# A change to a kernel

A Trainium2 kernel in raw Bass. Each change is traced through the code before it is run; then its result is given, and at the end why.

## The inputs

The reference program's inputs, by name, type and shape:

~~~text
x: float32 [1250, 512]
src: int32 [40000]
dst: int32 [40000]
edge_attr_32: float32 [40000, 32]
edge_attr_4: float32 [40000, 4]
L0_gnn_W_pre0: float32 [128, 128]
L0_gnn_b_pre0: float32 [128]
L0_gnn_W_pre1: float32 [128, 128]
L0_gnn_W_nd0: float32 [128, 128]
L0_gnn_b_nd0: float32 [128]
L0_gnn_W_nd1: float32 [128, 128]
L0_gnn_W_g1: float32 [256, 256]
L0_gnn_b_g1: float32 [256]
L0_gnn_W_g2: float32 [256, 256]
L0_gnn_b_g2: float32 [256]
L0_gnn_W_f1: float32 [32, 32]
L0_gnn_W_f2: float32 [32, 512]
L0_gnn_W_s1: float32 [384, 32]
L0_gnn_W_s2: float32 [32, 512]
L0_gnn_W_o0: float32 [128, 128]
L0_gnn_b_o0: float32 [128]
L0_gnn_W_o1: float32 [128, 128]
L0_ffn_router_w: float32 [8, 512]
L0_ffn_router_b: float32 [8]
L0_ffn_fc1_w: float32 [8, 2048, 512]
L0_ffn_fc1_b: float32 [8, 2048]
L0_ffn_fc2_w: float32 [8, 512, 1024]
L0_ffn_fc2_b: float32 [8, 512]
~~~

## The kernel

This version passes the check below. Parts that the changes do not touch are left out, as marked.

~~~python
import math
from contextlib import ExitStack
import numpy as np
import concourse.bass as bass
from concourse import mybir
F32 = mybir.dt.float32
F32R = mybir.dt.float32r
F16 = mybir.dt.float16
BF16 = mybir.dt.bfloat16
I32 = mybir.dt.int32
ALU = mybir.AluOpType
ACT = mybir.ActivationFunctionType
AXIS = mybir.AxisListType
N, D, E = 1250, 512, 40000
MUL = 128
G = 10
NG = N // G
EP = 125
EC = E // EP
# ... lines 20 to 22 left out
A_ID, B_ID, SH, ATTR = 32, 33, 34, 0
HID = 32
ROW = 3 * MUL + 4 * MUL
# ... lines 26 to 28 left out
NEXP = 8
FF = 1024
EPS = 1e-5
TILE = 256
TILE_BITS = 8
CHUNK = 3 * D + 2
UNITS = (2 * N - NEXP) // 128 + NEXP
SMALLS = NEXP - 1
BIGS = (UNITS - SMALLS) // 2
TILES = BIGS + SMALLS
SLOTS = BIGS * TILE + SMALLS * 128
ORDER = (0, 1, 10, 2, 11, 3, 12, 4, 5, 13, 6, 14, 7, 15, 8, 9, 16)
def wait(eng, sem, value):
    if isinstance(value, int) and value <= 0:
        return
    eng.wait_ge(sem, value)
def prepare(nc, a, keep, scratch):
    CB = 4
    RB = 8
    LEAD = 3
    BATCHES = EC // CB
    FRONT = 2
    NODE = ((3, 2, 2), (3, 2, 2), (3, 2, 2), (3, 2, 2), (3, 2, 2), (2, 2, 2), (2, 2, 2), (2, 2, 1), (2, 1, 1), (2, 1, 1))
    HALF = EC // 2
    with ExitStack() as ctx:
        def sb(name, shape, dt=F32):
            return ctx.enter_context(nc.sbuf_tensor(name, shape, dt))
        def ps(name, shape, dt=F32):
            return ctx.enter_context(nc.psum_tensor(name, shape, dt))
        def sem(name):
            return ctx.enter_context(nc.semaphore(name))
# ... lines 60 to 63 left out
        rank = sb("rank", [EP, G, EC])
        pos_i = sb("pos_i", [EP, EC], I32)
        part_i = sb("part_i", [EP, 2, EC], I32)
        part = sb("part", [EP, 2, EC])
# ... lines 68 to 70 left out
        iota_slot = sb("iota_slot", [EP, 128], BF16)
        in_tile = [sb(f"in_tile{k}", [EP, TILES_E], BF16) for k in range(RB * CB)]
        in_slot = [sb(f"in_slot{k}", [EP, CB, 128], BF16) for k in range(RB)]
        off_slot = sb("off_slot", [EP, CB, 128], BF16)
        small = sb("small", [EP, 5, G])
        cnt_i = sb("cnt_i", [EP, 2, G], I32)
        step_no = sb("step_no", [1, STEPS])
        step_f = sb("step_f", [1, STEPS])
        tri = sb("tri", [EP, EP])
        onesq = sb("onesq", [EP, EP])
        stats = sb("stats", [NG, G, 6])
        mv = sb("mv", [NG, G, 2])
        std = sb("std", [NG, G])
        std1 = sb("std1", [NG, G])
        rstd = sb("rstd", [NG, G])
# ... lines 86 to 96 left out
        ones_row = sb("ones_row", [1, NG])
# ... lines 98 to 139 left out
        xT_ps = sem("xT_ps")
# ... lines 141 to 214 left out
            def link(ins):
                done[0] += 1
                ins.then_inc(dve_step, 1)
                dve.wait_ge(dve_step, done[0])
# ... lines 219 to 262 left out
                dve.tensor_scalar(keep["acc"][:, t, :], keep["x"][:, t, :], mv[:, t, 0:1], rstd[:, t:t + 1],
                                  ALU.subtract, ALU.mult).then_inc(xn_ready, 1)
# ... lines 265 to 474 left out
def edges(nc, a, keep, scratch):
    U, V, R = 5, 6, 10
    with ExitStack() as ctx:
        def sb(name, shape, dt=F32):
            return ctx.enter_context(nc.sbuf_tensor(name, shape, dt))
        def ps(name, shape, dt=F32):
            return ctx.enter_context(nc.psum_tensor(name, shape, dt))
        def sem(name):
            return ctx.enter_context(nc.semaphore(name))
        rec = [sb(f"rec{k}", [128, 2, 2 * HID]) for k in range(R)]
        oh = [sb(f"oh{k}", [128, 2, NG]) for k in range(R)]
        rows = [sb(f"rows{k}", [128, 2, ROW]) for k in range(V)]
# ... lines 487 to 518 left out
        S = {n: sem(n) for n in names.split()}
# ... lines 520 to 535 left out
            def body(s):
                if exists(s + 5):
                    tables(s + 5)
            iterations(body)
        @block.gpsimd
        def _(pool):
# ... lines 542 to 552 left out
            def gather(s):
                k = s % V
                pool.wait_ge(rec_landed[s % U], 32 * (s // U + 1))
                wait(pool, S["u_ready"], s - V + 1)
                wait(pool, S["term_ready"], 6 * (s - V + 1))
                for t in range(2):
                    pool.indirect_dma_start(
                        out=rows[k][:, t, :], out_offset=None, in_=scratch["rows"],
                        in_offset=bass.IndirectOffsetOnAxis(ap=rec[s % R][:, t, B_ID:B_ID + 1].bitcast(I32), axis=0)
                    ).then_inc(rows_landed[k], 16)
# ... lines 563 to 569 left out
            def body(s):
                vectors(s, 0)
                vectors(s, 1)
                if exists(s + 5):
                    gather(s + 5)
                if exists(s + 9):
                    records(s + 9)
# ... lines 577 to 586 left out
        def _(dve):
# ... lines 588 to 656 left out
            def body(s):
# ... lines 658 to 678 left out
        def _(act):
# ... lines 680 to 694 left out
            def filters(s, t):
# ... lines 696 to 699 left out
                act.activation(fs[:, t, 0:2 * MUL], ps_f[:, 0:2 * MUL], ACT.Copy,
                               scale=rec[c][:, t, SH:SH + 1]).then_inc(S["fs_ready"], 1)
                act.activation(fs[:, t, 2 * MUL:4 * MUL], ps_f[:, 2 * MUL:4 * MUL], ACT.Copy).then_inc(S["fs_ready"], 1)
            def terms(s, t):
# ... lines 704 to 706 left out
                for m in range(3):
                    act.activation(term[s % 2][:, m, t, :], rows[k][:, t, (4 + m) * MUL:(5 + m) * MUL], ACT.Copy,
                                   scale=rec[c][:, t, SH + 1 + m:SH + 2 + m]).then_inc(S["term_ready"], 1)
# ... lines 710 to 719 left out
            def onehots(s):
# ... lines 721 to 724 left out
                for t in range(2):
                    act.activation(off[:, t:t + 1, :], keep["iota"][:, bass.ds(g, 1), :], ACT.Square, scale=-1.0,
                                   bias=rec[c][:, t, A_ID:A_ID + 1]).then_inc(S["off_ready"], 1)
# ... lines 728 to 730 left out
            def body(s):
# ... lines 732 to 750 left out
        def _(pe):
            def transposes(s):
                c = s % R
                pe.wait_ge(rec_landed[s % U], 32 * (s // U + 1))
                pe.wait_ge(S["oh_ready"], s + 1)
                wait(pe, S["recT_ready"], s)
                for t in range(2):
                    pe.transpose(ps_tr[0:NG, 1 + t, :], oh[c][:, t, :], keep["ident"][:, :])
                pe.transpose(ps_tr[0:3 * HID, 0, :], rec[c][:, :, :].rearrange("p t k -> p (t k)")[:, 0:3 * HID],
                             keep["ident"][:, :]).then_inc(S["tr_done"], 1)
# ... lines 761 to 802 left out
            def sums(s, t):
                c = s % R
                if t == 0:
                    wait(pe, S["acc_done"], s)
                    pe.wait_ge(S["w4_ready"], s + 1)
                pe.wait_ge(S["out1_done"], 2 * s + t + 1)
                pe.matmul(ps_sum[:, :], oh[c][:, t, :], feat[:, t, 0:4 * MUL], start=(t == 0), stop=False)
                pe.matmul(ps_sum[:, 0:MUL], oh[c][:, t, :], w4[:, t, :], start=False, stop=(t == 1)
                          ).then_inc(S["tile_summed"], 1)
            def body(s):
# ... lines 813 to 830 left out
            iterations(body)
def ffn(nc, a, keep, scratch, out):
# ... lines 833 to 844 stand in the diff
        def ps(name, shape, dt=F32):
            return ctx.enter_context(nc.psum_tensor(name, shape, dt))
# ... lines 847 to 905 stand in the diff
                             (bo0[:, :], a["L0_gnn_b_o0"].rearrange("(c p) -> c p", c=1)),
# ... lines 907 to 922 stand in the diff
            pool.iota(big_row[:, BIGS:TILES + 1], [[TILE, (SMALLS + 1) // 2], [0, 2]], base=TILE * BIGS,
# ... lines 924 to 941 stand in the diff
            def link(ins):
# ... lines 943 to 994 stand in the diff
            dve.tensor_tensor(gap[:, 0, :], top[:, :, 1], top[:, :, 0], ALU.subtract).then_inc(S["gap_ready"], 1)
            for t in range(G):
# ... lines 997 to 1003 stand in the diff
            link(ins)
            for e in range(NEXP):
                ins = dve.tensor_tensor_scan(rank[:, e, :], hit[:, e, :], zeros[:, :], 0.0, ALU.add, ALU.add)
            link(ins)
# ... lines 1008 to 1017 stand in the diff
            link(dve.tensor_copy(small[:, 1:3, :], cnt_i[:, 1:3, :]))
# ... lines 1019 to 1026 stand in the diff
            dve.tensor_scalar(small[:, 0, :], small[:, 0, :], -1.0, float(SLOTS - 128), ALU.mult, ALU.add)
            link(dve.tensor_tensor(odd[:, :, :], rank[:, :, :], by_expert(8), ALU.is_gt))
            dve.tensor_tensor(odd[:, :, :], odd[:, :, :], by_expert(0), ALU.mult)
            link(dve.tensor_tensor(rank[:, :, :], rank[:, :, :], by_expert(7), ALU.add))
            link(dve.tensor_tensor(rank[:, :, :], rank[:, :, :], odd[:, :, :], ALU.add))
# ... lines 1032 to 1040 stand in the diff
            dve.tensor_tensor(reach[:, :, :], *reached(big_row[:, 0:TILES], 5, TILES))
            dve.tensor_tensor(reach_odd[:, :, :], *reached(odd_row[:, :], 6, SMALLS))
            link(dve.tensor_scalar(by_odd[:, 1, :], odd_row[:, :], small[0:1, 4, NEXP - 1:NEXP], None, ALU.is_lt))
            dve.tensor_reduce(by_pair[:, :], reach[:, :, :], AXIS.X, ALU.add)
            link(dve.tensor_reduce(by_odd[:, 0, :], reach_odd[:, :, :], AXIS.X, ALU.add))
# ... lines 1046 to 1121 stand in the diff
    with ExitStack() as ctx:
        def sb(name, shape, dt=F32):
            return ctx.enter_context(nc.sbuf_tensor(name, shape, dt))
        def ps(name, shape, dt=F32):
# ... lines 1126 to 1135 stand in the diff
        b2_in = [sb(f"b2_in{i}", [2, D]) for i in range(U)]
        b2c = sb("b2c", [2, D], F32R)
        b2 = [sb(f"b2_{i}", [2, D], F32R) for i in range(U)]
# ... lines 1139 to 1141 left out
        ones2 = sb("ones2", [2, 128], F32R)
        gate = sb("gate", [128, 2, TILE])
# ... lines 1144 to 1167 stand in the diff
        @block.sync
# ... lines 1169 to 1201 stand in the diff
                s, f, _ = chunk(s, f)
                if split(s):
                    act.wait_ge(raw_in[f], 16 * s + 16)
                    act.activation(w1[f % 4][:, HI, :], raw[f][:, 0:2 * D], ACT.Copy).then_inc(S["w1_hi"], 1)
            def w2_hi(s, f):
                s, f, _ = chunk(s, f)
                if split(s):
                    act.activation(w2[f][:, HI, :], raw[f][:, 2 * D:3 * D], ACT.Copy).then_inc(S["w2_hi"], 1)
            def tokens(s, k):
                for j in range(SIZE[s]):
                    act.wait_ge(S["xT_ps"], UNIT[s] + j + 1)
                    if LARGE[s]:
                        act.activation(xT[LARGES[s] % U][:, HI, :, j * 128:(j + 1) * 128], ps_x[j][:, :, :], ACT.Copy
                                       ).then_inc(S["xT_hi"], 1)
# ... lines 1216 to 1233 stand in the diff
                    act.wait_ge(S["h_ps"], n + 1)
                    wait(act, S["a_ready"], n - 1)
                    t = 128 * SIZE[s]
                    act.activation(gate[:, f % 2, 0:t], ps_h[f % 4][:, 0, 0:t], ACT.Silu,
                                   bias=raw[f][:, 3 * D:3 * D + 1]).then_inc(S["gate_ready"], 1)
                    w1_hi(s, f + LAG)
                    if LARGE[s]:
                        act.wait_ge(S["a_ready"], n + 1)
                        act.activation(act_a[f % 4][:, HI, :], act_f[:, f % 2, :], ACT.Copy).then_inc(S["a_hi"], 1)
                    if f == LAG - 1 and has(s - 1):
                        results(s - 1)
                    w2_hi(s, f + LAG)
                    if f == 5 and has(s + 1):
                        tokens(s + 1, (k + 1) % U)
            act.wait_ge(S["set3"], 5)
            act.activation(ones2[:, :], ones_f[:, :], ACT.Copy).then_inc(S["ones_ready"], 1)
            tokens(0, 0)
            for f in range(LAG):
                w1_hi(0, f)
                w2_hi(0, f)
# ... lines 1254 to 1260 stand in the diff
            dve.memset(sign[:, :], -1.0).then_inc(S["set3"], 1)
            dve.memset(ones_f[:, :], 1.0).then_inc(S["set3"], 1)
# ... lines 1263 to 1285 left out
            def body(s, k):
                for f in range(FC):
# ... lines 1288 to 1291 left out
                    dve.scalar_tensor_tensor(product, ps_h[f % 4][:, 1, 0:t], raw[f][:, 3 * D + 1:3 * D + 2],
                                             gate[:, f % 2, 0:t], ALU.add, ALU.mult).then_inc(S["a_ready"], 1)
                    if LARGE[s]:
                        dve.wait_ge(S["a_hi"], LARGES[s] * FC + f + 1)
                        dve.tensor_tensor(act_a[f % 4][:, LO, :], act_f[:, f % 2, :],
                                          act_a[f % 4][:, HI, :].bitcast(F32), ALU.subtract).then_inc(S["a_split"], 1)
# ... lines 1298 to 1301 left out
            for f in range(LAG):
# ... lines 1303 to 1320 stand in the diff
                    for c in range(4):
                        ins = pe.transpose(ps_x[j][:, c, :], xs[:, j, c * 128:(c + 1) * 128], keep["ident"][:, :])
                    ins.then_inc(S["xT_ps"], 1)
            def up(s, k, f):
                n = s * FC + f
                if LARGE[s]:
                    pe.wait_ge(S["xT_ready"], 2 * LARGES[s] + 2)
                    pe.wait_ge(S["w1_ready"], LARGES[s] * FC + f + 1)
                else:
                    pe.wait_ge(S["x32_ready"], LITTLE[s] + 1)
                    pe.wait_ge(raw_in[f], 16 * s + 16)
# ... lines 1332 to 1366 left out
            def body(s, k):
                for f in range(FC):
                    up(s, k, f)
                    down(s, f - LAG)
                    if f == 4 and has(s + 1):
                        transposes(s + 1)
# ... lines 1373 to 1381 left out
def program(nc, a, out):
    with ExitStack() as ctx:
# ... lines 1384 to 1391 stand in the diff
        sb("ident", [128, 128])
        sb("half", [128, 1])
        with ExitStack() as gnn:
            ctx_, ctx = ctx, gnn
            sb("iota", [128, G, NG])
# ... lines 1397 to 1404 left out
            ctx = ctx_
        ffn(nc, a, keep, scratch, out)
def kernel(**inputs):
# ... lines 1408 to 1426 left out
    fc = FF // 128
# ... lines 1428 to 1431 left out
    i["b2"] = np.ascontiguousarray(np.stack([i["L0_ffn_fc2_b"]] * 2, axis=1))
# ... lines 1433 to 1438 stand in the diff
~~~

## The check

Each version is built for the chip and then run in the instruction-level simulator with its race detector on. The run must end, and the outputs must be finite and agree with the reference within bounds. A version can fail by a data race, a semaphore race, a deadlock, NaN or inf, wrong values, a read of memory that it has not written, or a refusal by the build. The simulator fills memory that was never written with NaN and refuses most reads of bytes that still belong to an earlier tile.

## Change 1, to the kernel above

~~~diff
--- before.py
+++ after.py
@@ -833,12 +833,17 @@
     with ExitStack() as ctx:
         def sb(name, shape, dt=F32):
             return ctx.enter_context(nc.sbuf_tensor(name, shape, dt))
-        plan = {"weight": sb("weight", [NG, 2, G]),
-                "slot": sb("slot", [NG, 2, G], I32),
-                "tile_expert": sb("tile_expert", [1, TILES], I32)}
-        route(nc, a, keep, scratch, plan)
+        fc = FF // 128
+        plan = {"weight": sb("weight", [128, UNITS]),
+                "token": sb("token", [128, UNITS], I32),
+                "tile_expert": sb("tile_expert", [1, TILES], I32),
+                "raw": [sb(f"raw{i}", [128, CHUNK]) for i in range(fc)],
+                "raw_in": [ctx.enter_context(nc.semaphore(f"raw_in{i}")) for i in range(fc)],
+                "xs": sb("xs_tile", [128, 2, D]),
+                "xs_in": ctx.enter_context(nc.semaphore("xs_in"))}
+        route(nc, a, keep, scratch, plan, out)
         experts(nc, a, keep, scratch, plan, out)
-def route(nc, a, keep, scratch, plan):
+def route(nc, a, keep, scratch, plan, out):
     with ExitStack() as ctx:
         def sb(name, shape, dt=F32):
             return ctx.enter_context(nc.sbuf_tensor(name, shape, dt))
@@ -847,59 +852,64 @@
         wo0 = sb("wo0", [128, MUL])
         wo1 = sb("wo1", [128, MUL])
         bo0 = sb("bo0", [1, MUL])
-        ones_row = sb("ones_row2", [1, NG])
+        ones = sb("ones2r", [128, NG])
         rw = sb("rw_s", [128, 4, NEXP])
         rb = sb("rb_s", [1, NEXP])
         eps_t = sb("eps_t2", [NG, 1])
         tri = sb("tri2", [NG, NG])
-        onesq = sb("onesq2", [NG, NG])
+        zeros = sb("zeros2", [NG, 2 * G])
+        zero_rows = sb("zero_rows", [128, D])
         big_row = sb("big_row", [1, TILES + 1])
         odd_row = sb("odd_row", [1, SMALLS])
+        iota_slot = sb("iota_place", [NG, 128])
+        iota_unit = sb("iota_unit", [NG, UNITS])
+        number = sb("number", [NG, 2, G])
+        spare = sb("spare", [128, 1])
         reach = sb("reach", [1, TILES, NEXP - 1])
         reach_odd = sb("reach_odd", [1, SMALLS, NEXP - 1])
         by_pair = sb("by_pair", [1, TILES])
         by_odd = sb("by_odd", [1, 4, SMALLS])
-        s1 = [sb(f"s1_{k}", [NG, D]) for k in range(2)]
         accT = [sb(f"accT{k}", [128, 4, NG]) for k in range(2)]
-        x3 = sb("x3", [NG, G, D])
+        x2T = [sb(f"x2T{k}", [128, 4, NG]) for k in range(2)]
+        router = sb("router", [NG, 2, NEXP])
         stats = sb("stats2", [NG, G, 6])
         mv = sb("mv2", [NG, G, 2])
-        mean = sb("mean2", [NG, G])
         std = sb("std2", [NG, G])
         rstd = sb("rstd2", [NG, G])
-        x3s = [sb(f"x3s{k}", [NG, D]) for k in range(2)]
-        x3Ts = [sb(f"x3Ts{k}", [128, 4, NG]) for k in range(2)]
+        shift = sb("shift2", [NG, G])
+        offset = sb("offset", [NG, G, NEXP])
         logit = sb("logit", [NG, G, NEXP])
         top = sb("top", [NG, G, 8])
         topi = sb("topi", [NG, G, 8], mybir.dt.uint32)
         choice = sb("choice", [NG, 2, G])
         gap = sb("gap", [NG, 3, G])
+        weight = sb("weight2", [NG, 2, G])
         hit = sb("hit", [NG, NEXP, 2 * G])
         odd = sb("odd", [NG, NEXP, 2 * G])
         rank = sb("rank2", [NG, NEXP, 2 * G])
         small = sb("small2", [NG, 9, NEXP])
-        zeros = sb("zeros2", [NG, 2 * G])
-        zero_slots = sb("zero_slots", [128, 3 * D])
         cnt_i = sb("cnt_i2", [NG, 3, NEXP], I32)
-        pos = sb("pos2", [NG, 2 * G])
+        pos_i = sb("pos_i2", [NG, 2 * G], I32)
+        part_i = sb("part_i2", [NG, 2, 2 * G], I32)
+        part = sb("part2", [NG, 2, 2 * G])
+        in_slot = sb("slot_hot2", [NG, 2 * G, 128])
+        in_unit = sb("unit_hot2", [NG, 2 * G, UNITS])
+        entry = sb("entry", [NG, 2 * G, 2, UNITS])
+        none = sb("none", [128, UNITS])
         ps_T = [ps(f"ps_T{k}", [128, 4, NG]) for k in range(2)]
         ps_o = [ps(f"ps_o{k}", [NG, 4, MUL]) for k in range(2)]
-        ps_l = [ps(f"ps_l{k}", [NG, NEXP]) for k in range(2)]
-        ps_cnt = ps("ps_cnt", [NG, 2, NEXP])
-        names = ("params_in zeros_set2 filled2 set2 tri_set dve2_step s1_ready accT_ps accT_ready o_ps x2_ready var2 std2_done x3s_ready "
-                 "x3_done x3T_ps x3T_ready l_ps l_ready gap_ready exp2_ready totals2 prefixed2 slots_ready sent")
+        ps_X = [ps(f"ps_X{k}", [128, 4, NG]) for k in range(2)]
+        ps_l = ps("ps_l", [NG, G, NEXP])
+        ps_c = ps("ps_c", [128, 4, NEXP])
+        ps_table = ps_T[0][:, :, :].rearrange("p c n -> p (c n)")[:, 0:2 * UNITS].rearrange("p (i u) -> p i u", i=2)
+        names = ("params_in set2 tri_set dve2_step accT_ps accT_ready o_ps x2_ready x2T_ps x2T_ready l_ps router_ps router_set "
+                 "var2 std2_done norm2_ready x3_ready out_set gap_ready exp2_ready totals2 prefixed2 planned slots_hot "
+                 "entries_ready table_ps tokens_ready")
         S = {n: ctx.enter_context(nc.semaphore(n)) for n in names.split()}
         block = ctx.enter_context(nc.Block())
-        def has(t):
-            return not isinstance(t, int) or t < G
-        def groups(eng, body):
-            for t in range(2):
-                body(t, t)
-            with eng.Fori(1, G // 2 - 1) as r:
-                for k in range(2):
-                    body(r * 2 + k, k)
-            for t in range(G - 2, G):
-                body(t, t % 2)
+        CONSTS = 11
+        def token_rows(table, t):
+            return [(slice(0, 112), table[t * NG:t * NG + 112, :]), (slice(112, NG), table[t * NG + 112:(t + 1) * NG, :])]
         @block.sync
         def _(sp):
             for dst, src in ((wo0[:, :], a["L0_gnn_W_o0"]), (wo1[:, :], a["L0_gnn_W_o1"]),
@@ -907,16 +917,27 @@
                              (rw[:, :, :], a["rw"].rearrange("(c p) e -> p c e", p=128)),
                              (rb[:, :], a["L0_ffn_router_b"].rearrange("(c p) -> c p", c=1))):
                 sp.dma_start(dst, src).then_inc(S["params_in"], 16)
-            sp.wait_ge(S["zeros_set2"], 1)
-            slots = scratch["x_slots"].rearrange("(k p f) d -> k p (f d)", p=128, f=3)
-            for i in range(SLOTS // 384):
-                sp.dma_start(slots[i], zero_slots[:, :]).then_inc(S["filled2"], 16)
+            sp.wait_ge(S["set2"], CONSTS)
+            sp.dma_start(scratch["x3"][N:N + 128, :], zero_rows[:, :]).then_inc(S["out_set"], 16)
+            sp.dma_start(out[N:N + 128, :], zero_rows[:, :]).then_inc(S["out_set"], 16)
+            for t in range(G):
+                sp.wait_ge(S["x2_ready"], 2 * t + 2)
+                for p, rows in token_rows(out, t):
+                    sp.dma_start(rows, keep["x"][p, t, :]).then_inc(S["out_set"], 16)
+            for t in range(G):
+                sp.wait_ge(S["x3_ready"], t + 1)
+                for p, rows in token_rows(scratch["x3"], t):
+                    sp.dma_start(rows, keep["acc"][p, t, :]).then_inc(S["out_set"], 16)
+            sp.wait_ge(S["planned"], 1)
+            e = sp.value_load(plan["tile_expert"][0:1, ORDER[0]:ORDER[0] + 1], min_val=0, max_val=NEXP - 1)
+            for f in range(FF // 128):
+                sp.dma_start(plan["raw"][f][:, :], a["wc"][bass.ds(e, 1), f:f + 1].rearrange("e f p w -> p (e f w)")
+                             ).then_inc(plan["raw_in"][f], 16)
         @block.gpsimd
         def _(pool):
-            pool.memset(zero_slots[:, :], 0.0).then_inc(S["zeros_set2"], 1)
-            pool.memset(ones_row[:, :], 1.0).then_inc(S["set2"], 1)
+            pool.memset(zero_rows[:, :], 0.0).then_inc(S["set2"], 1)
+            pool.memset(ones[:, :], 1.0).then_inc(S["set2"], 1)
             pool.memset(eps_t[:, :], EPS).then_inc(S["set2"], 1)
-            pool.memset(onesq[:, :], 1.0).then_inc(S["set2"], 1)
             pool.memset(zeros[:, :], 0.0).then_inc(S["set2"], 1)
             pool.iota(big_row[:, 0:BIGS], [[TILE, BIGS]], base=0, channel_multiplier=0,
                       allow_small_or_imprecise_dtypes=True).then_inc(S["set2"], 1)
@@ -924,18 +945,23 @@
                       channel_multiplier=0, allow_small_or_imprecise_dtypes=True).then_inc(S["set2"], 1)
             pool.iota(odd_row[:, :], [[-128, SMALLS]], base=128 * (SMALLS - 1), channel_multiplier=0,
                       allow_small_or_imprecise_dtypes=True).then_inc(S["set2"], 1)
-            pool.wait_ge(S["set2"], 7)
-            pool.affine_select(out=tri[:, :], in_=onesq[:, :], compare_op=ALU.is_ge,
+            pool.iota(iota_slot[:, :], [[1, 128]], base=0, channel_multiplier=0,
+                      allow_small_or_imprecise_dtypes=True).then_inc(S["set2"], 1)
+            pool.iota(iota_unit[:, :], [[1, UNITS]], base=0, channel_multiplier=0,
+                      allow_small_or_imprecise_dtypes=True).then_inc(S["set2"], 1)
+            pool.iota(number[:, :, :].rearrange("p i g -> p (i g)"), [[0, 2], [NG, G]], base=1, channel_multiplier=1,
+                      allow_small_or_imprecise_dtypes=True).then_inc(S["set2"], 1)
+            pool.iota(spare[:, :], [[0, 1]], base=N + 1, channel_multiplier=1,
+                      allow_small_or_imprecise_dtypes=True).then_inc(S["set2"], 1)
+            pool.wait_ge(S["set2"], CONSTS)
+            pool.affine_select(out=tri[:, :], in_=ones[0:NG, :], compare_op=ALU.is_ge,
                                fill=0.0, base=-1, pattern=[[1, NG]], channel_multiplier=-1).then_inc(S["tri_set"], 1)
-            pool.wait_ge(S["filled2"], 16 * (SLOTS // 384))
-            pool.wait_ge(S["x3_done"], G)
-            pool.wait_ge(S["slots_ready"], 1)
-            for i in range(2):
-                for t in range(G):
-                    pool.indirect_dma_start(
-                        out=scratch["x_slots"], out_offset=bass.IndirectOffsetOnAxis(ap=plan["slot"][:, i, t:t + 1], axis=0),
-                        in_=x3[:, t, :], in_offset=None).then_inc(S["sent"], 16)
-            pool.wait_ge(S["sent"], 16 * 2 * G)
+            pool.wait_ge(S["out_set"], 16 * (2 + 4 * G))
+            pool.wait_ge(S["tokens_ready"], 1)
+            for j in range(2):
+                pool.indirect_dma_start(
+                    out=plan["xs"][:, j, :], out_offset=None, in_=scratch["x3"],
+                    in_offset=bass.IndirectOffsetOnAxis(ap=plan["token"][:, j:j + 1], axis=0)).then_inc(plan["xs_in"], 16)
         @block.vector
         def _(dve):
             done = [0]
@@ -943,52 +969,32 @@
                 done[0] += 1
                 ins.then_inc(S["dve2_step"], 1)
                 dve.wait_ge(S["dve2_step"], done[0])
-            def sums(t, k):
-                wait(dve, S["accT_ps"], t - 1)
-                dve.tensor_scalar(s1[k][:, :].unsqueeze(1), keep["acc"][:, bass.ds(t, 1), :], 1.0, None, ALU.mult
-                                  ).then_inc(S["s1_ready"], 1)
-            def linear(t, k):
-                wait(dve, S["x2_ready"], 2 * t)
-                if has(t + 2):
-                    sums(t + 2, k)
-                if not isinstance(t, int) or t > 0:
-                    dve.bn_stats(stats[:, bass.ds(t - 1, 1), :].rearrange("p g s -> p (g s)"),
-                                 keep["x"][:, bass.ds(t - 1, 1), :].rearrange("p g d -> p (g d)"))
-                x_t = keep["x"][:, bass.ds(t, 1), :]
+            def statistics(t):
+                dve.wait_ge(S["x2_ready"], 2 * t + 2)
+                return dve.bn_stats(stats[:, t, :], keep["x"][:, t, :])
+            for t in range(G):
+                x_t = keep["x"][:, t, :]
                 dve.wait_ge(S["o_ps"], t + 1)
-                dve.tensor_tensor(x_t[:, :, 0:MUL], ps_o[k][:, 0:1, :], x_t[:, :, 0:MUL], ALU.add).then_inc(S["x2_ready"], 1)
-                x_v = x_t[:, :, MUL:D].rearrange("p g (u m) -> p (g m) u", m=3)
-                dve.tensor_tensor(x_v, ps_o[k][:, 1:4, :], x_v, ALU.add).then_inc(S["x2_ready"], 1)
-            sums(0, 0)
-            sums(1, 1)
-            groups(dve, linear)
-            dve.wait_ge(S["x2_ready"], 2 * G)
-            link(dve.bn_stats(stats[:, G - 1, :], keep["x"][:, G - 1, :]))
+                dve.tensor_tensor(x_t[:, MUL:D].rearrange("p (u m) -> p m u", m=3), ps_o[t % 2][:, 1:4, :],
+                                  x_t[:, MUL:D].rearrange("p (u m) -> p m u", m=3), ALU.add).then_inc(S["x2_ready"], 1)
+                dve.tensor_tensor(x_t[:, 0:MUL], ps_o[t % 2][:, 0, :], x_t[:, 0:MUL], ALU.add).then_inc(S["x2_ready"], 1)
+                if t > 0:
+                    statistics(t - 1)
+            link(statistics(G - 1))
             for t in range(G):
                 ins = dve.bn_aggr(mv[:, t, :], stats[:, t, :])
             ins.then_inc(S["var2"], 1)
             dve.wait_ge(S["var2"], 1)
-            link(dve.tensor_copy(mean[:, :], mv[:, :, 0]))
+            dve.wait_ge(S["router_set"], 1)
+            link(dve.tensor_tensor(offset[:, :, :], mv[:, :, 0:1].to_broadcast([NG, G, NEXP]),
+                                   router[:, 0:1, :].to_broadcast([NG, G, NEXP]), ALU.mult))
+            dve.wait_ge(S["l_ps"], G)
+            dve.tensor_tensor(logit[:, :, :], ps_l[:, :, :], offset[:, :, :], ALU.subtract)
             dve.wait_ge(S["std2_done"], 1)
             link(dve.reciprocal(rstd[:, :], std[:, :]))
-            def normed(t, k):
-                wait(dve, S["x3T_ps"], t - 1)
-                wait(dve, S["x3_done"], t - 1)
-                dve.tensor_scalar(x3s[k][:, :].unsqueeze(1), keep["x"][:, bass.ds(t, 1), :], mean[:, bass.ds(t, 1)],
-                                  rstd[:, bass.ds(t, 1)], ALU.subtract, ALU.mult).then_inc(S["x3s_ready"], 1)
-            def router(t, k):
-                dve.wait_ge(S["x3s_ready"], t + 1)
-                dve.tensor_scalar(x3[:, bass.ds(t, 1), :], x3s[k][:, :].unsqueeze(1), 1.0, None, ALU.mult
-                                  ).then_inc(S["x3_done"], 1)
-                if has(t + 2):
-                    normed(t + 2, k)
-                dve.wait_ge(S["l_ps"], t + 1)
-                dve.tensor_scalar(logit[:, bass.ds(t, 1), :], ps_l[k][:, :].unsqueeze(1), 1.0, None, ALU.mult
-                                  ).then_inc(S["l_ready"], 1)
-            normed(0, 0)
-            normed(1, 1)
-            groups(dve, router)
-            dve.wait_ge(S["l_ready"], G)
+            dve.scalar_tensor_tensor(shift[:, :], mv[:, :, 0], -1.0, rstd[:, :], ALU.mult, ALU.mult).then_inc(S["norm2_ready"], 1)
+            link(dve.tensor_tensor(logit[:, :, :], logit[:, :, :], rstd[:, :].unsqueeze(2).to_broadcast([NG, G, NEXP]), ALU.mult))
+            link(dve.tensor_tensor(logit[:, :, :], logit[:, :, :], router[:, 1:2, :].to_broadcast([NG, G, NEXP]), ALU.add))
             for t in range(G):
                 ins = dve.max(top[:, t, :], logit[:, t, :])
             link(ins)
@@ -997,7 +1003,7 @@
                 ins = dve.max_index(topi[:, t, :], top[:, t, :], logit[:, t, :])
             link(ins)
             link(dve.tensor_copy(choice[:, :, :], topi[:, :, 0:2].rearrange("p g i -> p i g")))
-            dve.wait_ge(S["set2"], 7)
+            dve.wait_ge(S["set2"], CONSTS)
             chosen = choice[:, :, :].rearrange("p i g -> p (i g)")
             for e in range(NEXP):
                 ins = dve.tensor_scalar(hit[:, e, :], chosen, float(e), None, ALU.is_equal)
@@ -1008,10 +1014,10 @@
             dve.tensor_copy(small[:, 0, :], rank[:, :, 2 * G - 1]).then_inc(S["totals2"], 1)
             dve.wait_ge(S["exp2_ready"], 1)
             link(dve.tensor_scalar(gap[:, 2, :], gap[:, 1, :], 1.0, None, ALU.add))
-            link(dve.reciprocal(plan["weight"][:, 0, :], gap[:, 2, :]))
-            link(dve.tensor_tensor(plan["weight"][:, 1, :], gap[:, 1, :], plan["weight"][:, 0, :], ALU.mult))
+            link(dve.reciprocal(weight[:, 0, :], gap[:, 2, :]))
+            link(dve.tensor_tensor(weight[:, 1, :], gap[:, 1, :], weight[:, 0, :], ALU.mult))
             dve.wait_ge(S["prefixed2"], 1)
-            link(dve.tensor_scalar(cnt_i[:, 0, :], ps_cnt[:, 1, :], 127.0, None, ALU.add))
+            link(dve.tensor_scalar(cnt_i[:, 0, :], ps_c[0:NG, 3, :], 127.0, None, ALU.add))
             dve.tensor_scalar(cnt_i[:, 1, :], cnt_i[:, 0, :], TILE_BITS, TILE_BITS,
                               ALU.logical_shift_right, ALU.logical_shift_left)
             link(dve.tensor_scalar(cnt_i[:, 2, :], cnt_i[:, 0, :], 128, None, ALU.bitwise_and))
@@ -1019,8 +1025,8 @@
             dve.tensor_tensor_scan(small[:, 3, :], small[:, 1, :], zeros[:, 0:NEXP], 0.0, ALU.add, ALU.add)
             link(dve.tensor_tensor_scan(small[:, 4, :], small[:, 2, :], zeros[:, 0:NEXP], 0.0, ALU.add, ALU.add))
             link(dve.tensor_tensor(small[:, 5:7, :], small[:, 3:5, :], small[:, 1:3, :], ALU.subtract))
-            dve.scalar_tensor_tensor(small[:, 7, :], ps_cnt[:, 0, :], -1.0, small[:, 5, :], ALU.add, ALU.add)
-            dve.scalar_tensor_tensor(small[:, 8, :], ps_cnt[:, 0, :], -1.0, small[:, 1, :], ALU.mult, ALU.add)
+            dve.scalar_tensor_tensor(small[:, 7, :], ps_c[0:NG, 2, :], -1.0, small[:, 5, :], ALU.add, ALU.add)
+            dve.scalar_tensor_tensor(small[:, 8, :], ps_c[0:NG, 2, :], -1.0, small[:, 1, :], ALU.mult, ALU.add)
             link(dve.tensor_tensor(small[:, 0, :], small[:, 3, :], small[:, 6, :], ALU.add))
             def by_expert(k):
                 return small[:, k, :].unsqueeze(2).to_broadcast([NG, NEXP, 2 * G])
@@ -1032,9 +1038,22 @@
             link(dve.tensor_tensor(rank[:, :, :], rank[:, :, :], hit[:, :, :], ALU.mult))
             link(dve.tensor_tensor(rank[:, 0:4, :], rank[:, 0:4, :], rank[:, 4:8, :], ALU.add))
             link(dve.tensor_tensor(rank[:, 0:2, :], rank[:, 0:2, :], rank[:, 2:4, :], ALU.add))
-            link(dve.tensor_tensor(pos[:, :], rank[:, 0, :], rank[:, 1, :], ALU.add))
-            dve.tensor_copy(plan["slot"][:, :, :], pos[:, :].rearrange("p (i g) -> p i g", i=2)
-                            ).then_inc(S["slots_ready"], 1)
+            link(dve.tensor_tensor(pos_i[:, :], rank[:, 0, :], rank[:, 1, :], ALU.add))
+            dve.tensor_scalar(part_i[:, 0, :], pos_i[:, :], 127, None, ALU.bitwise_and)
+            link(dve.tensor_scalar(part_i[:, 1, :], pos_i[:, :], 7, None, ALU.logical_shift_right))
+            link(dve.tensor_copy(part[:, :, :], part_i[:, :, :]))
+            def slots(first):
+                return dve.tensor_tensor(in_slot[:, first:first + G, :],
+                                         iota_slot[:, :].unsqueeze(1).to_broadcast([NG, G, 128]),
+                                         part[:, 0, first:first + G].unsqueeze(2).to_broadcast([NG, G, 128]), ALU.is_equal)
+            def spread(values):
+                return values.rearrange("p i g -> p (i g)").unsqueeze(2).to_broadcast([NG, 2 * G, UNITS])
+            link(dve.tensor_tensor(in_unit[:, :, :], iota_unit[:, :].unsqueeze(1).to_broadcast([NG, 2 * G, UNITS]),
+                                   part[:, 1, :].unsqueeze(2).to_broadcast([NG, 2 * G, UNITS]), ALU.is_equal))
+            dve.tensor_tensor(entry[:, :, 0, :], in_unit[:, :, :], spread(number[:, :, :]), ALU.mult)
+            dve.tensor_tensor(entry[:, :, 1, :], in_unit[:, :, :], spread(weight[:, :, :]), ALU.mult).then_inc(S["entries_ready"], 1)
+            slots(0).then_inc(S["slots_hot"], 1)
+            slots(G).then_inc(S["slots_hot"], 1)
             def reached(rows, k, n):
                 return (rows.unsqueeze(2).to_broadcast([1, n, NEXP - 1]),
                         small[0:1, k, 1:NEXP].unsqueeze(1).to_broadcast([1, n, NEXP - 1]), ALU.is_ge)
@@ -1046,76 +1065,107 @@
             link(dve.tensor_tensor(by_odd[:, 2, :], by_odd[:, 0, :], by_pair[:, BIGS:TILES], ALU.subtract))
             link(dve.tensor_tensor(by_odd[:, 3, :], by_odd[:, 2, :], by_odd[:, 1, :], ALU.mult))
             link(dve.tensor_tensor(by_pair[:, BIGS:TILES], by_pair[:, BIGS:TILES], by_odd[:, 3, :], ALU.add))
-            link(dve.tensor_copy(plan["tile_expert"][:, :], by_pair[:, :]))
+            dve.tensor_copy(plan["tile_expert"][:, :], by_pair[:, :]).then_inc(S["planned"], 1)
+            dve.wait_ge(S["table_ps"], 1)
+            link(dve.tensor_scalar(none[:, :], ps_table[:, 0, :], 0.0, spare[:, :], ALU.is_equal, ALU.mult))
+            dve.scalar_tensor_tensor(plan["token"][:, :], ps_table[:, 0, :], -1.0, none[:, :], ALU.add, ALU.add
+                                     ).then_inc(S["tokens_ready"], 1)
+            link(dve.tensor_copy(plan["weight"][:, :], ps_table[:, 1, :]))
         @block.scalar
         def _(act):
-            def linear(t, k):
+            act.preload_act_table_set("sqrt_and_others")
+            def turned_acc(t):
                 act.wait_ge(S["accT_ps"], t + 1)
                 wait(act, S["o_ps"], t - 1)
-                act.activation(accT[k][:, :, :], ps_T[k][:, :, :], ACT.Copy).then_inc(S["accT_ready"], 1)
-            groups(act, linear)
-            act.wait_ge(S["set2"], 7)
+                act.activation(accT[t % 2][:, :, :], ps_T[t % 2][:, :, :], ACT.Copy).then_inc(S["accT_ready"], 1)
+            def turned_x2(t):
+                act.wait_ge(S["x2T_ps"], t + 1)
+                wait(act, S["l_ps"], t - 1)
+                act.activation(x2T[t % 2][:, :, :], ps_X[t % 2][:, :, :], ACT.Copy).then_inc(S["x2T_ready"], 1)
+            turned_acc(0)
+            turned_acc(1)
+            act.wait_ge(S["router_ps"], 1)
+            act.activation(router[:, :, :], ps_c[0:NG, 0:2, :], ACT.Copy).then_inc(S["router_set"], 1)
+            for t in range(G):
+                if t + 2 < G:
+                    turned_acc(t + 2)
+                turned_x2(t)
+            act.wait_ge(S["set2"], CONSTS)
             act.wait_ge(S["var2"], 1)
             act.activation(std[:, :], mv[:, :, 1], ACT.Sqrt, bias=eps_t[:, :]).then_inc(S["std2_done"], 1)
-            def router(t, k):
-                act.wait_ge(S["x3T_ps"], t + 1)
-                wait(act, S["l_ps"], t - 1)
-                act.activation(x3Ts[k][:, :, :], ps_T[k][:, :, :], ACT.Copy).then_inc(S["x3T_ready"], 1)
-            groups(act, router)
+            act.preload_act_table_set("exp_and_others")
+            act.wait_ge(S["norm2_ready"], 1)
+            def normed(t):
+                act.activation(keep["acc"][:, t, :], keep["x"][:, t, :], ACT.Identity, scale=rstd[:, t:t + 1],
+                               bias=shift[:, t:t + 1]).then_inc(S["x3_ready"], 1)
+            for t in range(5):
+                normed(t)
             act.wait_ge(S["gap_ready"], 1)
             act.activation(gap[:, 1, :], gap[:, 0, :], ACT.Exp).then_inc(S["exp2_ready"], 1)
+            for t in range(5, G):
+                normed(t)
         @block.tensor
         def _(pe):
-            def transposes(t, k):
-                pe.wait_ge(S["s1_ready"], t + 1)
+            def turn_acc(t):
                 wait(pe, S["accT_ready"], t - 1)
                 for c in range(4):
-                    ins = pe.transpose(ps_T[k][:, c, :], s1[k][:, c * 128:(c + 1) * 128], keep["ident"][0:NG, 0:NG])
+                    ins = pe.transpose(ps_T[t % 2][:, c, :], keep["acc"][:, t, c * 128:(c + 1) * 128], keep["ident"][0:NG, 0:NG])
                 ins.then_inc(S["accT_ps"], 1)
-            def linear(t, k):
-                if has(t + 1):
-                    transposes(t + 1, 1 - k)
+            def turn_x2(t):
+                pe.wait_ge(S["x2_ready"], 2 * t + 2)
+                wait(pe, S["x2T_ready"], t - 1)
+                for c in range(4):
+                    ins = pe.transpose(ps_X[t % 2][:, c, :], keep["x"][:, t, c * 128:(c + 1) * 128], keep["ident"][0:NG, 0:NG])
+                ins.then_inc(S["x2T_ps"], 1)
+            def linear(t):
                 pe.wait_ge(S["accT_ready"], t + 1)
                 wait(pe, S["x2_ready"], 2 * t - 2)
-                pe.matmul(ps_o[k][:, 0, :], accT[k][:, 0, :], wo0[:, :], start=True, stop=False)
-                pe.matmul(ps_o[k][:, 0, :], ones_row[:, :], bo0[:, :], start=False, stop=True)
                 for m in range(3):
-                    ins = pe.matmul(ps_o[k][:, 1 + m, :], accT[k][:, 1 + m, :], wo1[:, :], start=True, stop=True)
-                ins.then_inc(S["o_ps"], 1)
-            transposes(0, 0)
+                    pe.matmul(ps_o[t % 2][:, 1 + m, :], accT[t % 2][:, 1 + m, :], wo1[:, :], start=True, stop=True)
+                pe.matmul(ps_o[t % 2][:, 0, :], accT[t % 2][:, 0, :], wo0[:, :], start=True, stop=False)
+                pe.matmul(ps_o[t % 2][:, 0, :], ones[0:1, :], bo0[:, :], start=False, stop=True).then_inc(S["o_ps"], 1)
+            def logits(t):
+                pe.wait_ge(S["x2T_ready"], t + 1)
+                for c in range(4):
+                    ins = pe.matmul(ps_l[:, t, :], x2T[t % 2][:, c, :], rw[:, c, :], start=(c == 0), stop=(c == 3))
+                ins.then_inc(S["l_ps"], 1)
+            turn_acc(0)
+            turn_acc(1)
             pe.wait_ge(S["params_in"], 16 * 5)
-            pe.wait_ge(S["set2"], 7)
-            groups(pe, linear)
-            def normed(t, k):
-                pe.wait_ge(S["x3s_ready"], t + 1)
-                wait(pe, S["x3T_ready"], t - 1)
-                for c in range(4):
-                    ins = pe.transpose(ps_T[k][:, c, :], x3s[k][:, c * 128:(c + 1) * 128], keep["ident"][0:NG, 0:NG])
-                ins.then_inc(S["x3T_ps"], 1)
-            def router(t, k):
-                if has(t + 1):
-                    normed(t + 1, 1 - k)
-                pe.wait_ge(S["x3T_ready"], t + 1)
-                wait(pe, S["l_ready"], t - 1)
-                for c in range(4):
-                    pe.matmul(ps_l[k][:, :], x3Ts[k][:, c, :], rw[:, c, :], start=(c == 0), stop=False)
-                pe.matmul(ps_l[k][:, :], ones_row[:, :], rb[:, :], start=False, stop=True).then_inc(S["l_ps"], 1)
-            pe.wait_ge(S["accT_ready"], G)
-            normed(0, 0)
-            groups(pe, router)
+            pe.wait_ge(S["set2"], CONSTS)
+            for c in range(4):
+                pe.matmul(ps_c[0:NG, 0, :], ones[:, :], rw[:, c, :], start=(c == 0), stop=(c == 3))
+            pe.matmul(ps_c[0:NG, 1, :], ones[0:1, :], rb[:, :], start=True, stop=True).then_inc(S["router_ps"], 1)
+            for t in range(G + 2):
+                if t < G:
+                    linear(t)
+                if t + 2 < G:
+                    turn_acc(t + 2)
+                if 1 <= t < G + 1:
+                    turn_x2(t - 1)
+                if t >= 2:
+                    logits(t - 2)
             pe.wait_ge(S["tri_set"], 1)
             pe.wait_ge(S["totals2"], 1)
-            pe.matmul(ps_cnt[:, 0, :], tri[:, :], small[:, 0, :], start=True, stop=True)
-            pe.matmul(ps_cnt[:, 1, :], onesq[:, :], small[:, 0, :], start=True, stop=True).then_inc(S["prefixed2"], 1)
+            pe.wait_ge(S["router_set"], 1)
+            pe.matmul(ps_c[0:NG, 2, :], tri[:, :], small[:, 0, :], start=True, stop=True)
+            pe.matmul(ps_c[0:NG, 3, :], ones[0:NG, :], small[:, 0, :], start=True, stop=True).then_inc(S["prefixed2"], 1)
+            pe.wait_ge(S["entries_ready"], 1)
+            pe.wait_ge(S["accT_ready"], G)
+            for c in range(2 * G):
+                if c % G == 0:
+                    pe.wait_ge(S["slots_hot"], c // G + 1)
+                ins = pe.matmul(ps_table.rearrange("p i u -> p (i u)"), in_slot[:, c, :],
+                                entry[:, c, :, :].rearrange("p i u -> p (i u)"), start=(c == 0), stop=(c == 2 * G - 1))
+            ins.then_inc(S["table_ps"], 1)
 def experts(nc, a, keep, scratch, plan, out):
     FC = FF // 128
     U = 2
     LAG = 2
-    YG = G // 2
     HI, LO = 0, 1
     LARGE = [k < BIGS for k in ORDER]
     SIZE = [2 if large else 1 for large in LARGE]
-    START = [k * TILE if k < BIGS else BIGS * TILE + (k - BIGS) * 128 for k in ORDER]
+    FIRST = [2 * k if k < BIGS else 2 * BIGS + k - BIGS for k in ORDER]
     UNIT = [sum(SIZE[:s]) for s in range(TILES + 1)]
     LARGES = [sum(LARGE[:s]) for s in range(TILES + 1)]
     LITTLE = [s - LARGES[s] for s in range(TILES + 1)]
@@ -1126,10 +1176,9 @@
             return ctx.enter_context(nc.psum_tensor(name, shape, dt))
         def sem(name):
             return ctx.enter_context(nc.semaphore(name))
-        raw = [sb(f"raw{i}", [128, CHUNK]) for i in range(FC)]
+        raw, raw_in, xs, xs_in = plan["raw"], plan["raw_in"], plan["xs"], plan["xs_in"]
         w1 = [sb(f"w1_{i}", [128, 2, 2 * D], F32R) for i in range(4)]
         w2 = [sb(f"w2_{i}", [128, 2, D], F32R) for i in range(FC)]
-        xs = sb("xs_tile", [128, 2, D])
         xT = [sb(f"xT_{i}", [128, 2, 4, TILE], F32R) for i in range(U)]
         x32 = [sb(f"x32_{i}", [128, 4, 128]) for i in range(U)]
         a32 = [sb(f"a32_{i}", [128, 128]) for i in range(4)]
@@ -1144,24 +1193,20 @@
         act_f = sb("act_f", [128, 2, TILE])
         act_a = [sb(f"act_a{i}", [128, 2, TILE], F32R) for i in range(4)]
         y = sb("y", [128, 2, D])
-        yg = [keep["acc"][:, 2 * i:2 * i + 2, :] for i in range(YG)]
         ps_h = [ps(f"ps_h{i}", [128, 2, TILE]) for i in range(4)]
         ps_y = [ps(f"ps_y{i}", [128, D]) for i in range(2)]
         ps_x = [ps(f"ps_x{i}", [128, 4, 128]) for i in range(2)]
         names = ("set3 ones_ready xT_ps xT_hi xT_ready b2c_ready b2_ready w1_hi w1_ready w2_hi w2_ready gate_ready h_ps "
-                 "x32_ready chunk_done a_ready a_hi a_split y_ps y_ready x4_first x4_done xs_in")
+                 "x32_ready chunk_done a_ready a_hi a_split y_ps y_ready b2_in")
         S = {n: sem(n) for n in names.split()}
-        raw_in = [sem(f"raw_in{i}") for i in range(FC)]
-        y_out = sem("y_out")
-        yg_in = [sem(f"yg_in{i}") for i in range(YG)]
-        stored = sem("stored")
+        added = sem("added")
         block = ctx.enter_context(nc.Block())
         def has(s):
             return 0 <= s < TILES
         def split(s):
             return has(s) and LARGE[s]
-        def rows_of(table, s):
-            return table[START[s]:START[s] + 128 * SIZE[s], :].rearrange("(j p) d -> p j d", p=128)
+        def places(s, j):
+            return slice(FIRST[s] + j, FIRST[s] + j + 1)
         def chunk(s, f):
             s, f = s + f // FC, f % FC
             return s, f, LARGES[s] * FC + f
@@ -1169,33 +1214,38 @@
         def _(sp):
             def load(s, k):
                 e = sp.value_load(plan["tile_expert"][0:1, ORDER[s]:ORDER[s] + 1], min_val=0, max_val=NEXP - 1)
-                wait(sp, S["xT_ps"], UNIT[s])
-                sp.dma_start(xs[:, 0:SIZE[s], :], rows_of(scratch["x_slots"], s)).then_inc(S["xs_in"], 16)
-                sp.dma_start(b2_in[k][:, :], a["b2"][bass.ds(e, 1)].rearrange("e p d -> p (e d)")).then_inc(S["xs_in"], 16)
-                for f in range(FC):
+                wait(sp, S["b2_ready"], s - 1)
+                sp.dma_start(b2_in[k][:, :], a["b2"][bass.ds(e, 1)].rearrange("e p d -> p (e d)")).then_inc(S["b2_in"], 16)
+                for f in range(FC if s > 0 else 0):
                     if split(s - 1):
                         sp.wait_ge(S["a_ready"], (s - 1) * FC + f + 1)
-                    elif has(s - 1):
+                    else:
                         sp.wait_ge(S["chunk_done"], LITTLE[s - 1] * FC + f + 1)
                     sp.dma_start(raw[f][:, :], a["wc"][bass.ds(e, 1), f:f + 1].rearrange("e f p w -> p (e f w)")
                                  ).then_inc(raw_in[f], 16)
             for s in range(TILES):
                 load(s, s % U)
-            for t in range(G):
-                sp.wait_ge(S["x4_done"], t + 1)
-                sp.dma_start(out[t * NG:(t + 1) * NG, :], keep["x"][:, t, :]).then_inc(stored, 16)
-            sp.wait_ge(stored, 16 * G)
         @block.gpsimd
         def _(pool):
-            pool.wait_ge(y_out, 16 * TILES)
-            for t in range(G):
-                if t >= YG:
-                    pool.wait_ge(S["x4_done"], t - YG + 1)
-                for i in range(2):
+            def gather(s):
+                if has(s):
+                    pool.wait_ge(S["xT_ps"], UNIT[s])
+                    for j in range(SIZE[s]):
+                        pool.indirect_dma_start(
+                            out=xs[:, j, :], out_offset=None, in_=scratch["x3"],
+                            in_offset=bass.IndirectOffsetOnAxis(ap=plan["token"][:, places(s, j)], axis=0)).then_inc(xs_in, 16)
+            def scatter(s):
+                for j in range(SIZE[s]):
+                    pool.wait_ge(S["y_ready"], UNIT[s] + j + 1)
+                    wait(pool, added, 16 * (UNIT[s] + j))
                     pool.indirect_dma_start(
-                        out=yg[t % YG][:, i, :], out_offset=None, in_=scratch["y_slots"],
-                        in_offset=bass.IndirectOffsetOnAxis(ap=plan["slot"][:, i, t:t + 1], axis=0)
-                    ).then_inc(yg_in[t % YG], 16)
+                        out=out, out_offset=bass.IndirectOffsetOnAxis(ap=plan["token"][:, places(s, j)], axis=0),
+                        in_=y[:, j, :], in_offset=None, compute_op=ALU.add).then_inc(added, 16)
+            gather(1)
+            for s in range(TILES):
+                gather(s + 2)
+                scatter(s)
+            pool.wait_ge(added, 16 * UNITS)
         @block.scalar
         def _(act):
             def w1_hi(s, f):
@@ -1216,18 +1266,17 @@
                     else:
                         act.activation(x32[LITTLE[s] % U][:, :, :], ps_x[j][:, :, :], ACT.Copy).then_inc(S["x32_ready"], 1)
                 wait(act, S["b2_ready"], s)
-                act.wait_ge(S["xs_in"], 32 * s + 32)
+                act.wait_ge(S["b2_in"], 16 * s + 16)
                 act.activation(b2c[:, :], b2_in[k][:, :], ACT.Copy, scale=sign[:, :]).then_inc(S["b2c_ready"], 1)
             def results(s):
-                wait(act, y_out, 16 * s)
+                wait(act, added, 16 * UNIT[s])
                 for j in range(SIZE[s]):
                     if LARGE[s]:
                         act.wait_ge(S["y_ps"], 2 * LARGES[s] + j + 1)
                     else:
                         act.wait_ge(S["chunk_done"], LITTLE[s + 1] * FC)
-                    act.activation(y[:, j, :], ps_y[j][:, :], ACT.Copy).then_inc(S["y_ready"], 1)
-                act.wait_ge(S["y_ready"], UNIT[s + 1])
-                act.dma_start(rows_of(scratch["y_slots"], s), y[:, 0:SIZE[s], :]).then_inc(y_out, 16)
+                    act.activation(y[:, j, :], ps_y[j][:, :], ACT.Copy, scale=plan["weight"][:, places(s, j)]
+                                   ).then_inc(S["y_ready"], 1)
             def body(s, k):
                 for f in range(FC):
                     n = s * FC + f
@@ -1254,7 +1303,6 @@
             for s in range(TILES):
                 body(s, s % U)
             results(TILES - 1)
-            act.wait_ge(y_out, 16 * TILES)
         @block.vector
         def _(dve):
             dve.memset(is_lo[:, :], 1.0).then_inc(S["set3"], 1)
@@ -1303,18 +1351,10 @@
                 w_lo(0, f)
             for s in range(TILES):
                 body(s, s % U)
-            for t in range(G):
-                dve.wait_ge(yg_in[t % YG], 32 * (t // YG + 1))
-                x_t = keep["x"][:, t, :]
-                dve.scalar_tensor_tensor(x_t, yg[t % YG][:, 0, :], plan["weight"][:, 0, t:t + 1], x_t,
-                                         ALU.mult, ALU.add).then_inc(S["x4_first"], 1)
-                dve.wait_ge(S["x4_first"], t + 1)
-                dve.scalar_tensor_tensor(x_t, yg[t % YG][:, 1, :], plan["weight"][:, 1, t:t + 1], x_t,
-                                         ALU.mult, ALU.add).then_inc(S["x4_done"], 1)
         @block.tensor
         def _(pe):
             def transposes(s):
-                pe.wait_ge(S["xs_in"], 32 * s + 32)
+                pe.wait_ge(xs_in, 16 * UNIT[s + 1])
                 wait(pe, S["xT_ready"], 2 * LARGES[s])
                 wait(pe, S["x32_ready"], LITTLE[s])
                 for j in range(SIZE[s]):
@@ -1384,8 +1424,7 @@
         keep = {}
         def sb(name, shape, dt=F32):
             keep[name] = ctx.enter_context(nc.sbuf_tensor(name, shape, dt))
-        scratch = {"x_slots": nc.dram_tensor("x_slots", (SLOTS, D), F32, kind="Internal").ap(),
-                   "y_slots": nc.dram_tensor("y_slots", (SLOTS, D), F32, kind="Internal").ap(),
+        scratch = {"x3": nc.dram_tensor("x3_rows", (N + 128, D), F32, kind="Internal").ap(),
                    "rows": nc.dram_tensor("node_rows", (N, ROW), F32, kind="Internal").ap()}
         sb("x", [NG, G, D])
         sb("acc", [NG, G, D])
@@ -1433,6 +1472,6 @@
     nc = _bacc.Bacc("TRN2", target_bir_lowering=False, num_devices=1)
     arrays = {"in_" + n: i[n] for n in _INS}
     a = {n: nc.dram_tensor("in_" + n, i[n].shape, mybir.dt.from_np(i[n].dtype), kind="ExternalInput").ap() for n in _INS}
-    out = nc.dram_tensor("out_x", (N, D), F32, kind="ExternalOutput").ap()
+    out = nc.dram_tensor("out_x", (N + 128, D), F32, kind="ExternalOutput").ap()
     program(nc, a, out)
-    return _run(nc, [arrays], core_ids=[0]).results[0]["out_x"]
+    return _run(nc, [arrays], core_ids=[0]).results[0]["out_x"][:N]
~~~

### Trace

1. The diff, in order.
- `ffn`: `plan` gains `raw`, `raw_in`, `xs`, `xs_in`, with `weight` and `token` now [128, UNITS].
- `route` tensors: `ps_X` ×2, one `ps_l`, one `ps_c`, and `ps_table` as a view of `ps_T[0]`. `CONSTS = 11`.
- `route` SP: writes `out` and `scratch["x3"]` (`out_set`), then loads the first `raw` chunks.
- `route` Pool: four more iotas, then two gathers into `xs`.
- `route` DVE, ACT, PE: transposes directly from `acc` and `x`, logits corrected for the mean afterwards, slot table by one-hot matmul.
- `experts` SP: `b2` load on `b2_in`, guarded by `b2_ready`; no `raw` loads for s = 0.
- `experts` Pool: gather and accumulating scatter (`added`). ACT: weight in `results`. The final DVE combine is removed.
- `program`: `x3` gets N+128 rows, `out` N+128, cut to `[:N]`.

2. Constants. UNITS = 2492//128 + 8 = 27, SMALLS 7, BIGS 10, TILES 17. `SIZE` starts 2, 2, 1, 2 and sums to 27; `UNIT` = 0, 2, 4, 5, 7. `set2` receives four memsets, three old iotas and four new ones: 11, equal to `CONSTS`. `out_set` receives 2 + 20 + 20 = 42 DMAs, equal to 2 + 4·G. `params_in` is 5 DMAs, 80.

3. PSUM in `route`: `ps_T` 2, `ps_o` 2, `ps_X` 2, `ps_l` 1 and `ps_c` 1 make 8 banks at one each, which fits exactly.

4. SBUF in `experts`. Printed bytes per partition: `x` and `acc` 40960, `ident` 512, `half` 4, `raw` 8·6152 = 49216, `xs` 4096, `w1` 32768, `w2` 32768, `xT` 16384, `x32` 4096, `a32` 2048, `b2_in` 4096, `b2c` 2048, `b2` 4096, `ones2` 512, `gate` 2048, `act_f` 2048, `act_a` 8192, `y` 4096, and the plan's small tensors 108 + 108 + 68. That is 210272 of about 212992. Lines 1139 to 1141 are left out. The growth is only 56 bytes, since `raw` and `xs` merely move, so no overflow follows from the printed lines.

5. Linear pipeline. `turn_acc(2)` reuses `ps_T[0]` after `accT_ready` 1; `turned_acc(2)` reuses `accT[0]` after `o_ps` 1; `linear(2)` reuses `ps_o[0]` after `x2_ready` 2. PE t = 1 runs `linear(1)`, `turn_acc(3)` (`accT_ready` 2), `turn_x2(0)` (`x2_ready` 2). PE t = 2 runs `linear(2)`, which needs `accT_ready` 3, from ACT's t = 0 `turned_acc(2)`; that needs only `accT_ps` 3 and `o_ps` 1. In the middle, t = 5: `logits(3)` needs `x2T_ready` 4, and ACT's `turned_x2(3)` needs `x2T_ps` 4 from PE t = 4. At t = 11 only `logits(9)` remains. No cycle.

6. Written bits in shared banks. `ps_o` region 0 is started last and its accumulation follows immediately, so no later `start=True` clears it in between. The groups in `ps_l` and `ps_c` each finish before the next starts. Are `ps_c` columns 2 and 3 written while ACT reads 0 and 1? `pe.wait_ge(S["router_set"], 1)` orders them.

7. Table. `ps_T[0]` is free: `pe.wait_ge(S["accT_ready"], G)`. One-hot slots times `number` yield token+1; an empty slot gives 0, so `none` = N+1+p and the token is N+p, distinct by partition and within N+128 rows. The value rows are zeros written by SP and the weight is 0. A unit holds one expert, so a token appears there once; the unique-index rule for accumulating scatters, which the Trainium skill gives under "DMA: Bandwidth & Descriptors", is met.

8. Normalisation. `(x·rw − mean·sum(rw))·rstd + rb` matches the removed form. `shift` = −mean·rstd, with `norm2_ready` after the linked `rstd`. `normed` overwrites `acc` after `l_ps` reached G, hence after all `turn_acc`. SP reads `acc` after `x3_ready`. Pool's gather waits for the full `out_set` and `tokens_ready`.

9. `xs` in `experts`. Tile 0 needs `xs_in` 32, exactly both gathers. `gather(1)` waits `xT_ps` ≥ 2, so it starts only after `transposes(0)` passed its wait. `gather(s + 2)` waits `UNIT[s + 2]`, met in PE body s at f = 4. Tile 1 needs 64, tile 2 needs 80, the last 432. Totals each time, with nothing later in flight.

10. `y` and `added`. `scatter` waits for each preceding scatter; `results(s)` waits `added` ≥ 16·`UNIT[s]` before overwriting `y`. Tile 0: 0; tile 1: 32; tile 16: 16·26. The next scatter needs a `y_ready` issued after that wait. Closed.

11. `b2_in`, one semaphore for all tiles. Can load s+1 be in flight while the wait for s is open? The lines: `wait(sp, S["b2_ready"], s - 1)`, then the DMA with `.then_inc(S["b2_in"], 16)`, then `for f in range(FC if s > 0 else 0)`. The reader: `act.wait_ge(S["b2_in"], 16 * s + 16)`.
- s = 0: `wait` with −1 returns at once; DMA 0 into `b2_in[0]`; no loop trips.
- s = 1: a `value_load`, `wait` with 0 returns at once; DMA 1 into `b2_in[1]` on the same semaphore, straight behind DMA 0.
- ACT `tokens(0, 0)` waits for 16 and reads `b2_in[0]`.
Both DMAs can be outstanding, each adding up to 16 in separate increments, so increments of DMA 1 can help meet the 16. The Trainium skill, under "DMA: Bandwidth & Descriptors", says exactly this: with two in-flight DMAs on one semaphore, the threshold can pass before the first has landed, and completion is not FIFO per issuing engine.

12. Was this closed before? The removed `wait(sp, S["xT_ps"], UNIT[s])` held load 1 until `xT_ps` 2, and `transposes(0)` first waited `xs_in` 32, which included the b2 DMA. The removed wait carried that order. For s = 2, load 1's raw loop waits `a_ready` through f = 7 of tile 0, whose gates come after `tokens(1)` at f = 5, so later tiles are ordered. Only the first pair is exposed.

13. Weighing. Routing, table, scatter and space close on printed lines. What remains is the unordered pair of increments on `b2_in` against the wait for 16, present in program order on every run. Its forecast is a semaphore race; whether stale `b2_in[0]` bytes are also read depends on timing and comes second.

Verdict before the run: it fails with a semaphore race (chance of passing: 17 in 100).

### Result

The version failed with a semaphore race.

~~~text
SemaphoreRace: Activation (I-41875) waits for semaphore $248 b2_in >= 16, which can be met by SP (I-40630) (incremented it to 16) and also by SP (I-40644) (incremented it to 32): on hardware the wait may pass after either.
~~~

## Trying a fix

Step 11 found it. The message's Activation wait `b2_in >= 16` is tile 0's in `tokens(0, 0)`; SP's increments to 16 and 32 are the `b2` DMAs of `load(0, 0)` and `load(1, 1)`. The repair must order the second behind the first's landing.

~~~diff
--- before.py
+++ after.py
@@ -1216,4 +1216,5 @@
                 e = sp.value_load(plan["tile_expert"][0:1, ORDER[s]:ORDER[s] + 1], min_val=0, max_val=NEXP - 1)
                 wait(sp, S["b2_ready"], s - 1)
+                wait(sp, S["b2_in"], 16 * s)
                 sp.dma_start(b2_in[k][:, :], a["b2"][bass.ds(e, 1)].rearrange("e p d -> p (e d)")).then_inc(S["b2_in"], 16)
                 for f in range(FC if s > 0 else 0):
~~~

SP now issues `b2` DMA s only after the s earlier ones have added 16 each, so its increments follow all that the ACT wait for 16 * s + 16 counted up to tile s - 1. The new wait depends only on DMAs already issued, so it adds no cycle, and it takes no space. `raw_in`, `xs_in` and `added` are ordered by their printed waits. A second fault in code that the stopped run had not reached is the remaining risk. Chance of passing: 85 in 100.

The patched version passed the check.

The run confirms that holding each `b2` DMA for its predecessors removes the race; the patched version was not run on a chip. The fault is cured, giving up the overlap of the first two `b2` loads. The s earlier DMAs make 16 * s, the threshold of tile s - 1's ACT wait. That the repair "must" order the second DMA behind the first's landing was too strict: issuing it after ACT's wait for 16 has passed, or giving each `b2_in` buffer its own semaphore, would remove this race too. For `raw_in`, the forecast partly guessed at left-out `chunk_done` lines.

## Why change 1 failed

The deciding rule is the Trainium skill's, under "DMA: Bandwidth & Descriptors": two DMAs in flight on one semaphore can fill the first one's count together. An increment outside a wait's count is safe when ordered after the wait or after the increments that it counts. Before the change, `wait(sp, S["xT_ps"], UNIT[s])` gave that order. On SP the sequencer posts 16 - k at once; with an outer dimension of 2, k is likely 2, so 14 + 14 can exceed 16 before data lands. A chip could read stale `b2_in[0]`; not run.

The trace in hindsight. The forecast was right. Step 11 decided it by running s = 0 and s = 1 through `wait`, and step 12 found the order that the removed `xT_ps` wait had carried. The recounts hold: `set2` 11, `out_set` 42, 210272 bytes, `xs_in` thresholds 32, 64, 80 and 432. Step 4's space total omits left-out tensors. Step 12's "Only the first pair is exposed" rests on left-out `chunk_done` lines wherever a single-unit tile stands before. The patched version's pass settles, for the simulator, the doubts on space, routing, `xs_in` and `added`, whose printed lines it keeps.

To carry over. When a change splits loads off a shared semaphore or drops a wait before a DMA, run the first two trips: if two DMAs on one semaphore can be in flight, a wait for the first one's total proves nothing about it.
